# A change to a kernel

A Trainium2 kernel in raw Bass for eight cores. Each change is traced through the code before it is run; then its result is given, and at the end why.

## The inputs

From the reference program:

~~~python
kernel_name = 'mk_recurrent_d1_jaxref_1024_8ab2b6'
def setup_inputs(seed: int = 0):
    np.random.seed(seed)
    _w = jnp.asarray
    def _L0_attn_setup():
        import jax, jax.numpy as jnp
        import numpy as np
        D_MODEL = 1024
        NUM_HEADS = 16
        D_K = D_MODEL // NUM_HEADS
        ROPE_THETA = 10000.0
        def _apply_rope(t):
            S, dk = (t.shape[-2], t.shape[-1])
            inv_freq = 1.0 / ROPE_THETA ** (jnp.arange(0, dk, 2) / dk)
            angles = jnp.outer(jnp.arange(S), inv_freq)
            cos = jnp.repeat(jnp.cos(angles), 2, axis=-1).astype(t.dtype)
            sin = jnp.repeat(jnp.sin(angles), 2, axis=-1).astype(t.dtype)
            t_even = t[..., 0::2]
            t_odd = t[..., 1::2]
            t_rot = jnp.stack([-t_odd, t_even], axis=-1).reshape(t.shape)
            return t * cos + t_rot * sin
        key = jax.random.key(seed)
        kx, kq, kk, kv, ko = jax.random.split(key, 5)
        B, S = (4, 2048)
        std = (2.0 / (D_MODEL + D_MODEL)) ** 0.5
        def w(k):
            return jax.random.truncated_normal(k, -3.0, 3.0, (D_MODEL, D_MODEL), jnp.float32) * std
        return {'x': jax.random.normal(kx, (B, S, D_MODEL), jnp.float32), 'Wq': w(kq), 'Wk': w(kk), 'Wv': w(kv), 'Wo': w(ko)}
    _L0_attn_in = _L0_attn_setup()
    def _L0_ffn_setup():
        import jax, jax.numpy as jnp
        import numpy as np
        B, S, H, F, G = (8, 2048, 1024, 4096, 128)
        EPS = 1e-05
        def _dequant(q, scales, g):
            K, N = q.shape
            w = (q.astype(jnp.float32) - 128.0).reshape(K // g, g, N) * scales[:, None, :]
            return w.reshape(K, N)
        key = jax.random.key(seed)
        ks = jax.random.split(key, 8)
        x = jax.random.normal(ks[0], (B, S, H), dtype=jnp.float32)
        ln_gamma = jnp.ones((H,), jnp.float32)
        ln_beta = jnp.zeros((H,), jnp.float32)
        fc1_q = jax.random.randint(ks[1], (H, F), 0, 256, dtype=jnp.int32)
        fc2_q = jax.random.randint(ks[2], (F, H), 0, 256, dtype=jnp.int32)
        fc1_scales = jax.random.uniform(ks[3], (H // G, F), jnp.float32) * 0.02 + 0.001
        fc2_scales = jax.random.uniform(ks[4], (F // G, H), jnp.float32) * 0.02 + 0.001
        fc1_bias = jax.random.normal(ks[5], (F,), jnp.float32) * 0.02
        fc2_bias = jax.random.normal(ks[6], (H,), jnp.float32) * 0.02
        return {'x': x, 'ln_gamma': ln_gamma, 'ln_beta': ln_beta, 'fc1_q': fc1_q, 'fc1_scales': fc1_scales, 'fc1_bias': fc1_bias, 'fc2_q': fc2_q, 'fc2_scales': fc2_scales, 'fc2_bias': fc2_bias}
    _L0_ffn_in = _L0_ffn_setup()
    _d = {
        "L0_attn_x": _L0_attn_in["x"],
        "L0_attn_Wq": _L0_attn_in["Wq"],
        "L0_attn_Wk": _L0_attn_in["Wk"],
        "L0_attn_Wv": _L0_attn_in["Wv"],
        "L0_attn_Wo": _L0_attn_in["Wo"],
        "L0_ffn_ln_gamma": _L0_ffn_in["ln_gamma"],
        "L0_ffn_ln_beta": _L0_ffn_in["ln_beta"],
        "L0_ffn_fc1_q": _L0_ffn_in["fc1_q"],
        "L0_ffn_fc1_scales": _L0_ffn_in["fc1_scales"],
        "L0_ffn_fc1_bias": _L0_ffn_in["fc1_bias"],
        "L0_ffn_fc2_q": _L0_ffn_in["fc2_q"],
        "L0_ffn_fc2_scales": _L0_ffn_in["fc2_scales"],
        "L0_ffn_fc2_bias": _L0_ffn_in["fc2_bias"],
    }
    _x0 = _d["L0_attn_x"]
    _d["L0_attn_x"] = jax.random.normal(jax.random.fold_in(jax.random.key(seed), 1), (8, 2048, 1024), dtype=_x0.dtype)
    del _x0
    return _d
~~~

## The kernel

This version passes the check below. Parts that the changes do not touch are left out, as marked.

~~~python
import numpy as np
import ml_dtypes
from contextlib import ExitStack
import concourse.bass as bass
import concourse.mybir as mybir
from concourse.bass_utils import run_bass_kernel_spmd
F32 = mybir.dt.float32
BF16 = mybir.dt.bfloat16
I32 = mybir.dt.int32
AF = mybir.ActivationFunctionType
ALU = mybir.AluOpType
AX = mybir.AxisListType
S = 2048
D = 1024
H = 16
DK = 64
F = 4096
NT = S // 128
NCH = D // 128
NFC = F // 128
NP = H // 2
EPS = 1e-5
LN8 = float(np.log(0.125))
BASE = 16896
TOP = 229344
class Eng:
    def __init__(self, sem):
        self.sem = sem
        self.n = 0
        self.items = []
        self.seen = {}
    def do(self, fn):
        self.items.append(fn)
    def tick(self, fn):
        self.n += 1
        self.items.append(lambda e: fn(e).then_inc(self.sem, 1))
        return (self.sem, self.n)
    def wait(self, *toks):
        for tok in toks:
            if tok is None:
                continue
            sem, v = tok
            if self.seen.get(sem.num, 0) >= v:
                continue
            self.seen[sem.num] = v
            self.items.append(lambda e, sem=sem, v=v: e.wait_ge(sem, v))
    def dma(self, slot, out, in_):
        slot.n += 16
        self.items.append(lambda e: e.dma_start(out=out, in_=in_).then_inc(slot.sem, 16))
        return (slot.sem, slot.n)
class Slot:
    def __init__(self, sem):
        self.sem = sem
        self.n = 0
def fap(t, dims, offset=0):
    return bass.AP(t, offset, [[t.shape[1], 128]] + [list(d) for d in dims])
def build_nc():
    nc = bass.Bass("TRN2", target_bir_lowering=False)
    nc.sbuf_base = TOP
    x_d = nc.dram_tensor("x", [S, D], F32, kind="ExternalInput")
    wq_d = nc.dram_tensor("wq", [NP * 128, D], F32, kind="ExternalInput")
    wk_d = nc.dram_tensor("wk", [NP * 128, D], F32, kind="ExternalInput")
    wv_d = nc.dram_tensor("wv", [D, D], F32, kind="ExternalInput")
    wo_d = nc.dram_tensor("wo", [D, D], F32, kind="ExternalInput")
    gam_d = nc.dram_tensor("ln_gamma", [128, NCH], F32, kind="ExternalInput")
    bet_d = nc.dram_tensor("ln_beta", [128, NCH], F32, kind="ExternalInput")
    q1_d = nc.dram_tensor("fc1_q", [NFC * 128, D], I32, kind="ExternalInput")
    s1_d = nc.dram_tensor("fc1_scales", [NFC, D], F32, kind="ExternalInput")
    b1_d = nc.dram_tensor("fc1_bias", [128, NFC], F32, kind="ExternalInput")
    q2_d = nc.dram_tensor("fc2_q", [F, D], I32, kind="ExternalInput")
    s2_d = nc.dram_tensor("fc2_scales", [NFC, D], F32, kind="ExternalInput")
    b2_d = nc.dram_tensor("fc2_bias", [D], F32, kind="ExternalInput")
    ths_d = nc.dram_tensor("ths", [128, S], F32, kind="ExternalInput")
    thc_d = nc.dram_tensor("thc", [128, S], F32, kind="ExternalInput")
    idn_d = nc.dram_tensor("ident", [128, 128], F32, kind="ExternalInput")
    msk_d = nc.dram_tensor("cmask", [128, 128], F32, kind="ExternalInput")
    out_d = nc.dram_tensor("out", [S, D], F32, kind="ExternalOutput")
    y_d = nc.dram_tensor("y_spill", [8 * 128, NFC * 256], BF16, kind="Internal")
    w1_d = nc.dram_tensor("w1_deq", [NFC * 128, D], BF16, kind="Internal")
    w2_d = nc.dram_tensor("w2_deq", [F, D], BF16, kind="Internal")
    g2_d = nc.dram_tensor("g2_row", [16, 128], F32, kind="Internal")
    def at(name, cols, dt, off):
        return nc.alloc_sbuf_tensor_at(name, [128, cols], dt, offset=off).ap().tensor
    pos = [BASE]
    def const(name, cols, dt, size):
        off = pos[0]
        pos[0] += (cols * size + 31) // 32 * 32
        return at(name, cols, dt, off)
    gam = const("gam", NCH, F32, 4)
    bet = const("bet", NCH, F32, 4)
    b1 = const("b1", NFC, F32, 4)
    b2h = const("b2h", D, F32, 4)
    idn = const("idn", 128, BF16, 2)
    idn_f = const("idn_f", 128, F32, 4)
    msk = const("msk", 128, BF16, 2)
    ones64 = const("ones64", 64, BF16, 2)
    hsel = const("hsel", 32, BF16, 2)
    ones_row = const("ones_row", 128, BF16, 2)
    mv = const("mv", 2 * NT, F32, 4)
    bst = const("bst", 24, F32, 4)
    r1 = const("r1", NT, F32, 4)
    lnv = const("lnv", NT, F32, 4)
    g2t = const("g2t", NT, F32, 4)
    g2b = const("g2b", 128, F32, 4)
    eps = const("eps", 1, F32, 4)
    ln8 = const("ln8", 1, F32, 4)
    nm = const("nm", 2, F32, 4)
    nm2 = const("nm2", 4, F32, 4)
    stb = const("stb", 2, BF16, 2)
    negub = const("negub", NP, F32, 4)
    def region(size):
        off = pos[0]
        pos[0] += size
        assert pos[0] <= TOP, pos[0]
        return off
    RA, RB, RC = region(32768), region(32768), region(32768)
    RD = region(16384)
    RE = region(20480)
    RF = region(12288)
    RG = region(18432)
    RH = region(8192)
    RI = region(8192)
    RK = region(20480)
    xn = at("xn", NCH * S, BF16, RA)
    v_tm = at("v_tm", NT * D, BF16, RB)
    o_fm = at("o_fm", NP * S, BF16, RC)
    qb = [[at(f"qk{i}{j}", S, BF16, RD + 8192 * i + 4096 * j) for j in range(2)] for i in range(2)]
    raw = [at(f"raw{j}", S, BF16, RE + 4096 * j) for j in range(2)]
    swp = [at(f"swp{j}", S, BF16, RE + 8192 + 4096 * j) for j in range(2)]
    sq = at("sq", S, BF16, RE + 16384)
    pbuf = [at(f"pb{i}", 1024, BF16, RF + 2048 * i) for i in range(6)]
    linv = [at(f"linv{i}", 512, F32, RG + 2048 * i) for i in range(2)]
    wqk = [[at(f"wqk{i}{j}", 1024, BF16, RH + 4096 * i + 2048 * j) for j in range(2)] for i in range(2)]
    cos_t = at("cos_t", S, BF16, RI)
    sin_t = at("sin_t", S, BF16, RI + 4096)
    dq_at = [(RK, RK + 8192, RK + 16384), (RK + 4096, RK + 12288, RK + 18432), (RG + 4096, RG + 8192, RG + 12288)]
    dqi = [at(f"dqi{i}", 1024, I32, dq_at[i][0]) for i in range(3)]
    dqs = [at(f"dqs{i}", 1024, F32, dq_at[i][1]) for i in range(3)]
    dqo = [at(f"dqo{i}", 1024, BF16, dq_at[i][2]) for i in range(3)]
    xbuf = [at(f"xbuf{i}", D, F32, RK + 4096 * i) for i in range(4)]
    xnb = [at(f"xnb{i}", D, BF16, RK + 16384 + 2048 * i) for i in range(2)]
    wv = [at(f"wv{p}", NCH * 256, BF16, RC + 4096 * (4 + p)) for p in range(4)]
    ths = at("ths_sb", S, F32, RG)
    thc = at("thc_sb", S, F32, RG + 8192)
    g2_rep = at("g2_rep", S, BF16, RI)
    w2a = at("w2a", 16 * D, BF16, RB)
    w2b = at("w2b", 16 * D, BF16, RD)
    w1t = [at(f"w1t{i}", D, BF16, RH + 2048 * i) for i in range(4)]
    yst = [at(f"yst{i}", S, BF16, RF + 4096 * i) for i in range(3)]
    wo = at("wo_sb", NCH * D, BF16, RG)
    ybuf = [at("ybuf0", NFC * 256, BF16, RK), at("ybuf1", NFC * 256, BF16, RA),
            at("ybuf2", NFC * 256, BF16, RA + 16384)]
    xt = [at(f"xt{i}", D, F32, RI + 4096 * i) for i in range(2)]
    tf = [at(f"tf{i}", D, F32, RF + 4096 * i) for i in range(2)]
    with ExitStack() as es:
        def sem(name):
            return es.enter_context(nc.semaphore(name))
        PE, VE, SC, GP, SP = (Eng(sem(n)) for n in ("cPE", "cVE", "cSC", "cGP", "cSP"))
        def slot(name):
            return Slot(sem(name))
        ps = [es.enter_context(nc.psum_tensor(f"ps{i}", [128, 1024], F32)) for i in range(4)]
        fb = [ps[3][:, 0:512], ps[3][:, 512:1024]]
        sl_c, sl_cp, sl_cm = slot("sC"), slot("sCP"), slot("sCM")
        sl_x = [slot(f"sX{i}") for i in range(4)]
        sl_th = slot("sTH")
        sl_wv = [slot(f"sWV{i}") for i in range(4)]
        sl_w = [slot(f"sW{i}") for i in range(2)]
        sl_sw = [slot(f"sSW{i}") for i in range(2)]
        sl_dl = [slot(f"sDL{i}") for i in range(3)]
        sl_ds = [slot(f"sDS{i}") for i in range(3)]
        sl_g, sl_gr = slot("sG"), slot("sGR")
        sl_w1 = [slot(f"sW1{i}") for i in range(4)]
        sl_w2 = slot("sW2")
        sl_wo = slot("sWO")
        sl_ys = [slot(f"sYS{i}") for i in range(3)]
        sl_y = [slot(f"sY{i}") for i in range(3)]
        sl_xt = [slot(f"sXT{i}") for i in range(2)]
        sl_o = [slot(f"sO{i}") for i in range(2)]
        now = [0]
        put_off = []
        heavy = [False]
        def later(n, fn):
            put_off.append((now[0] + n, fn))
        def step():
            now[0] += 1
            heavy[0] = False
            due = [p for p in put_off if p[0] <= now[0]]
            for p in due:
                put_off.remove(p)
            for p in due:
                p[1]()
        t_c = None
# ... lines 193 to 200 left out
        GP.wait(t_eps)
        GP.do(lambda e: e.memset(hsel[0:64, 0:1], 1.0))
        t_gp0 = GP.tick(lambda e: e.memset(hsel[64:128, 1:2], 1.0))
        def load_wqk(m, wait=None):
            GP.wait(wait)
            GP.dma(sl_w[m % 2], wqk[m % 2][0][:], wq_d[128 * m:128 * (m + 1), :])
            return GP.dma(sl_w[m % 2], wqk[m % 2][1][:], wk_d[128 * m:128 * (m + 1), :])
        t_wqk = {0: load_wqk(0)}
        t_x = {0: (sl_x[0].sem, 16)}
        t_xn, t_T, t_ev, t_ag, t_r1 = {}, {}, {}, {}, {}
        def load_x(t):
            if t >= 4:
                SP.wait(t_xn[t - 4])
            t_x[t] = SP.dma(sl_x[t % 4], xbuf[t % 4][:], x_d[128 * t:128 * (t + 1), :])
        def stats(t):
            xb = xbuf[t % 4]
            o = 12 * (t % 2)
            VE.wait(t_x[t])
            VE.do(lambda e: e.bn_stats(bst[:, o:o + 6], xb[:, 0:512]))
            tok = VE.tick(lambda e: e.bn_stats(bst[:, o + 6:o + 12], xb[:, 512:1024]))
            VE.wait(tok)
            t_ag[t] = VE.tick(lambda e: e.bn_aggr(mv[:, 2 * t:2 * t + 2], bst[:, o:o + 12]))
            SC.wait(t_ag[t], t_eps)
            tok = SC.tick(lambda e: e.activation(lnv[:, t:t + 1], mv[:, 2 * t + 1:2 * t + 2], AF.Ln,
                                                 bias=eps[:, 0:1]))
            SC.wait(tok)
            t_r1[t] = SC.tick(lambda e: e.activation(r1[:, t:t + 1], lnv[:, t:t + 1], AF.Exp, scale=-0.5))
        def norm(t):
            xb, xo = xbuf[t % 4], xnb[t % 2]
            VE.wait(t_r1[t], t_T.get(t - 2))
            t_xn[t] = VE.tick(lambda e: e.tensor_scalar(
                xo[:], xb[:], mv[:, 2 * t:2 * t + 1], r1[:, t:t + 1], ALU.subtract, ALU.mult))
        def transp(t):
            xo = xnb[t % 2]
            pt = fb[t % 2].bitcast(BF16)
            PE.wait(t_xn[t], t_idn, t_ev.get(t - 2))
            for fc in range(NCH):
                fn = (lambda fc: lambda e: e.transpose(
                    pt[:, 128 * fc:128 * (fc + 1)], xo[:, 128 * fc:128 * (fc + 1)], idn[:]))(fc)
                if fc < NCH - 1:
                    PE.do(fn)
                else:
                    t_T[t] = PE.tick(fn)
            SC.wait(t_T[t])
            t_ev[t] = SC.tick(lambda e: e.activation(
                fap(xn, [[S, NCH], [1, 128]], offset=128 * t),
                pt.rearrange("p (a b) -> p a b", b=128), AF.Copy))
        f_free = {0: None, 1: None}
        f_next = [0]
        t_raw, t_sq, t_nq, t_swap, t_rope = {}, {}, {}, {}, {}
        t_sqf = [None]
        t_last_s = {}
        t_unit = {}
        t_wv, t_v, t_vmm = {}, {}, {}
        t_nm, t_neg, t_row, t_stb, t_trn = {}, {}, {}, {}, {}
        def take_bank():
            b = f_next[0] % 2
            f_next[0] += 1
            PE.wait(f_free[b])
            return b
        def unit(m, j, tg, bank=None, free=None):
            state = {}
            def one(fc):
                if fc == 0:
                    if bank is None:
                        state["b"] = take_bank()
                        state["p"] = fb[state["b"]]
                    else:
                        PE.wait(free)
                        state["p"] = bank
                    PE.wait(t_wqk[m], t_ev[4 * tg + 3])
                p = state["p"]
                w = wqk[m % 2][j]
                fn = (lambda e: e.matmul(p, w[:, 128 * fc:128 * (fc + 1)],
                                         xn[:, S * fc + 512 * tg:S * fc + 512 * (tg + 1)],
                                         start=(fc == 0), stop=(fc == NCH - 1)))
                if fc < NCH - 1:
                    PE.do(fn)
                    return
                tok = PE.tick(fn)
                t_unit[(m, j, tg)] = tok
                VE.wait(tok, t_rope.get((m - 1, j)))
                t_raw[(m, j, tg)] = VE.tick(lambda e: e.tensor_copy(raw[j][:, 512 * tg:512 * (tg + 1)], p))
                if bank is None:
                    f_free[state["b"]] = t_raw[(m, j, tg)]
                if tg == 3:
                    swap(m, j)
                    square(m, j)
                    later(3, lambda: rope(m, j))
                    if j == 1 and m + 2 < NP:
                        t_wqk[m + 2] = load_wqk(m + 2, tok)
            return [(1.0, (lambda fc: lambda: one(fc))(fc)) for fc in range(NCH)]
        def load_wv(p):
            t_wv[p] = GP.dma(sl_wv[p], fap(wv[p], [[256, NCH], [1, 256]]),
                             bass.AP(wv_d, 256 * p, [[D, 128], [128 * D, NCH], [1, 256]]))
        def v_unit(p, t2, bank=None, free=None):
            state = {}
            def one(u, fc):
                t = 2 * t2 + u
                if (u, fc) == (0, 0):
                    if bank is None:
                        state["b"] = take_bank()
                        state["p"] = fb[state["b"]]
                    else:
                        PE.wait(free)
                        state["p"] = bank
                    PE.wait(t_wv[p], t_ev[2 * t2 + 1])
                z = state["p"]
                fn = (lambda e: e.matmul(
                    z[:, 256 * u:256 * (u + 1)], xn[:, S * fc + 128 * t:S * fc + 128 * (t + 1)],
                    wv[p][:, 256 * fc:256 * (fc + 1)], start=(fc == 0), stop=(fc == NCH - 1)))
                if (u, fc) != (1, NCH - 1):
                    PE.do(fn)
                    return
                tok = PE.tick(fn)
                t_vmm[p] = tok
                VE.wait(tok)
                t_v[(p, t2)] = VE.tick(lambda e: e.tensor_copy(
                    fap(v_tm, [[D, 2], [1, 256]], offset=2 * D * t2 + 256 * p),
                    z.rearrange("p (a b) -> p a b", b=256)))
                if bank is None:
                    f_free[state["b"]] = t_v[(p, t2)]
            return [(0.5, (lambda u, fc: lambda: one(u, fc))(u, fc)) for u in range(2) for fc in range(NCH)]
        def swap(m, j):
            SP.wait(t_raw[(m, j, 3)], t_rope.get((m - 1, j)))
            for a, b in ((0, 32), (32, 0), (64, 96), (96, 64)):
                t_swap[(m, j)] = SP.dma(sl_sw[j], swp[j][a:a + 32, :], raw[j][b:b + 32, :])
        def square(m, j):
            VE.wait(t_raw[(m, j, 3)], t_sqf[0])
            t_sq[(m, j)] = VE.tick(lambda e: e.tensor_mul(sq[:], raw[j][:], raw[j][:]))
        def norm_mm(m, j):
            b = take_bank()
            PE.wait(t_sq[(m, j)], t_gp0)
            for tg in range(4):
                fn = (lambda tg: lambda e: e.matmul(
                    ps[3][32 * tg:32 * (tg + 1), 512 * b:512 * (b + 1)], hsel[:],
                    sq[:, 512 * tg:512 * (tg + 1)], start=True, stop=True,
                    tile_position=(0, 32 * tg), skip_group_check=True))(tg)
                if tg < 3:
                    PE.do(fn)
                else:
                    tok = PE.tick(fn)
            t_sqf[0] = tok
            VE.wait(tok)
            if j == 0:
                VE.wait(t_trn.get(m - 1))
            t_nm[(m, j)] = VE.tick(lambda e: e.reduce_max(nm[:, j:j + 1], fb[b], axis=AX.X))
            f_free[b] = t_nm[(m, j)]
        def bound_rows(m):
            b = take_bank()
            PE.wait(t_nm[(m, 0)], t_nm[(m, 1)], t_c)
            PE.do(lambda e: e.transpose(ps[3][0:1, 512 * b:512 * b + 128], nm[:, 0:1], idn_f[:]))
            tok = PE.tick(lambda e: e.transpose(ps[3][0:1, 512 * b + 128:512 * b + 256], nm[:, 1:2], idn_f[:]))
            t_trn[m] = tok
            VE.wait(tok)
            tok = VE.tick(lambda e: e.reduce_max(
                nm2[0:1, 0:2], ps[3][0:1, 512 * b:512 * b + 256].rearrange("p (a b) -> p a b", b=128), axis=AX.X))
            f_free[b] = tok
            VE.wait(tok)
            tok = VE.tick(lambda e: e.tensor_scalar(
                nm2[0:1, 2:3], nm2[0:1, 0:1], nm2[0:1, 1:2], 1e-18, ALU.mult, ALU.max))
            SC.wait(tok, t_gp0)
            tok = SC.tick(lambda e: e.activation(nm2[0:1, 3:4], nm2[0:1, 2:3], AF.Ln))
            SC.wait(tok)
            tok = SC.tick(lambda e: e.activation(nm2[0:1, 2:3], nm2[0:1, 3:4], AF.Exp, scale=0.5,
                                                 bias=ln8[0:1, 0:1]))
            VE.wait(tok)
            t_stb[m] = VE.tick(lambda e: e.tensor_scalar(
                stb[0:1, 0:1], nm2[0:1, 2:3], 1.0, -1.0, ALU.add, ALU.mult))
        def bound_bc(m):
            b = take_bank()
            PE.wait(t_stb[m])
            tok = PE.tick(lambda e: e.matmul(fb[b][:, 0:1], ones_row[0:1, :], stb[0:1, 0:1], start=True, stop=True))
            VE.wait(tok)
            t_neg[m] = VE.tick(lambda e: e.tensor_copy(negub[:, m:m + 1], fb[b][:, 0:1]))
            f_free[b] = t_neg[m]
        def rope(m, j):
            def by_sin():
                heavy[0] = True
                VE.wait(t_swap[(m, j)], t_cos)
                VE.do(lambda e: e.tensor_mul(swp[j][:], swp[j][:], sin_t[:]))
            def by_cos():
                heavy[0] = True
                tok = VE.tick(lambda e: e.tensor_mul(raw[j][:], raw[j][:], cos_t[:]))
                later(max(1, 7 + 20 * (m - 1) - now[0]), lambda: add(tok))
            def add(tok):
                heavy[0] = True
                VE.wait(tok, t_last_s.get(m - 2))
                t_rope[(m, j)] = VE.tick(lambda e: e.tensor_add(qb[m % 2][j][:], raw[j][:], swp[j][:]))
            by_sin()
            later(1, by_cos)
        for t in range(1, 4):
            load_x(t)
        load_c = [(idn_f, idn_d[:]), (gam, gam_d[:]), (bet, bet_d[:]), (b1, b1_d[:]),
                  (b2h, bass.AP(b2_d, 0, [[0, 128], [1, D]]))]
        t_cos = None
        stats(0)
        for t in range(NT):
            if t + 1 < NT:
                stats(t + 1)
            norm(t)
            if t + 4 < NT:
                load_x(t + 4)
            transp(t)
            if t == 2:
                GP.wait(t_x[3])
                load_wv(0)
            if t == 11:
                for dst, src in load_c:
                    t_c = SP.dma(sl_c, dst[:], src)
                SP.dma(sl_th, thc[:], thc_d[:])
                t_th = SP.dma(sl_th, ths[:], ths_d[:])
            if t % 4 == 3:
                tg = t // 4
                def first_qk(j):
                    for _, fn in unit(0, j, tg, bank=ps[2][:, 512 * j:512 * (j + 1)], free=t_raw.get((0, j, tg - 1))):
                        fn()
                first_qk(0)
                for k in range(2):
                    t2 = 2 * tg + k
                    for _, fn in v_unit(0, t2, bank=ps[k][:, 0:512], free=t_v.get((0, t2 - 2))):
                        fn()
                if tg == 3:
                    for b in range(2):
                        f_free[b] = t_ev[NT - 2 + b]
                    norm_mm(0, 0)
                first_qk(1)
        t_g2t = [None]
        def g2_chain():
            VE.wait(t_c, t_r1[NT - 1])
            tok = VE.tick(lambda e: e.tensor_mul(g2t[:], r1[:], r1[:]))
            VE.wait(tok)
            tok = VE.tick(lambda e: e.tensor_mul(g2t[:], g2t[:], fap(mv, [[2, NT]], offset=1)))
            SC.wait(tok)
            tok = SC.tick(lambda e: e.activation(lnv[:], g2t[:], AF.Ln, bias=eps[:, 0:1]))
            SC.wait(tok)
            tok = SC.tick(lambda e: e.activation(g2t[:], lnv[:], AF.Exp, scale=-0.5))
            t_g2t[0] = tok
            VE.do(lambda e: e.tensor_scalar_mul(b2h[:], b2h[:], 0.5))
        def g2_row():
            b = take_bank()
            PE.wait(t_g2t[0], t_c)
            tok = PE.tick(lambda e: e.transpose(ps[3][0:16, 512 * b:512 * b + 128], g2t[:, 0:16], idn_f[:]))
            VE.wait(tok)
            tok = VE.tick(lambda e: e.tensor_copy(g2b[0:16, :], ps[3][0:16, 512 * b:512 * b + 128]))
            f_free[b] = tok
            SP.wait(tok)
            t_row[0] = SP.dma(sl_g, g2_d[:], g2b[0:16, :])
        g2_chain()
        SC.wait(t_th)
        SC.do(lambda e: e.activation(cos_t[:], thc[:], AF.Sin))
        t_cos = SC.tick(lambda e: e.activation(sin_t[:], ths[:], AF.Sin))
        GP.wait(t_x[NT - 1])
        load_wv(1)
        t_wqk[1] = load_wqk(1)
        for p in range(2, 4):
            load_wv(p)
        order = [("v", 1, range(0, 2)), ("q", 1, None), ("q", 2, None), ("v", 1, range(2, 8)), ("q", 3, None), ("q", 4, None),
                 ("v", 2, range(8)), ("q", 5, None), ("q", 6, None), ("v", 3, range(8)), ("q", 7, None)]
        extra = [(4.0, (1.0, lambda: norm_mm(0, 1))),
                 (9.0, (0.2, lambda: bound_rows(0))), (17.0, (0.1, lambda: bound_bc(0))),
                 (26.0, (0.1, lambda: g2_row()))]
        units = []
        at_pos = 0.0
        for what, m, part in order:
            if what == "q":
                extra.append((at_pos + 38, (1.0, (lambda m: lambda: norm_mm(m, 0))(m))))
                extra.append((at_pos + 70, (1.0, (lambda m: lambda: norm_mm(m, 1))(m))))
                extra.append((at_pos + 76, (0.2, (lambda m: lambda: bound_rows(m))(m))))
                extra.append((at_pos + 84, (0.1, (lambda m: lambda: bound_bc(m))(m))))
                for j in range(2):
                    for tg in range(4):
                        units += unit(m, j, tg)
            else:
                for t2 in part:
                    units += v_unit(m, t2)
# ... lines 477 to 479 left out
        while units or extra:
            if extra and (extra[0][0] <= at_pos or not units):
# ... lines 482 to 484 left out
                else:
                    fill.append(extra.pop(0)[1])
            else:
                fill.append(units.pop(0))
                at_pos += fill[-1][0]
        filled = [0.0]
        def fill_to(target):
            while fill and filled[0] + 0.5 * fill[0][0] <= target:
                cost, fn = fill.pop(0)
                filled[0] += cost
                fn()
        total = sum(c for c, _ in fill)
        lead = 33.0
        fill_to(15.0)
        for _ in range(6):
            step()
        fill_to(lead)
        jobs = [(0, c) for c in range(NFC)] + [(1, c) for c in range(NFC)]
        n_att = 48
        t_dl, t_dv, t_ds = {}, {}, {}
        on_set = {}
        t_free0 = [t_xn[NT - 1], t_T[NT - 1], t_T[NT - 2], t_cos]
        def dq_set(k):
            return k % 3 if k < n_att else k % 2
        def dq_load(k):
            w, c = jobs[k]
            qd, sd = ((q1_d, s1_d), (q2_d, s2_d))[w]
            i = dq_set(k)
            if i in on_set:
                SP.wait(t_dv[on_set[i]])
            else:
                SP.wait(*t_free0)
            on_set[i] = k
            SP.dma(sl_dl[i], dqi[i][:], qd[128 * c:128 * (c + 1), :])
            t_dl[k] = SP.dma(sl_dl[i], dqs[i][:], bass.AP(sd, c * D, [[0, 128], [1, D]]))
        t_dso = {}
        def dq_do(k, dst=None):
            i = dq_set(k)
            out = dqo[i][:] if dst is None else dst
            VE.wait(t_dl[k], *t_free0)
            if dst is None:
                VE.wait(t_dso.get(i))
            t_dv[k] = VE.tick(lambda e: e.scalar_tensor_tensor(
                out, dqi[i][:], -128.0, dqs[i][:], ALU.add, ALU.mult))
        def dq_store(k):
            w, c = jobs[k]
            i = dq_set(k)
            SP.wait(t_dv[k])
            t_ds[k] = SP.dma(sl_ds[i], (w1_d, w2_d)[w][128 * c:128 * (c + 1), :], dqo[i][:])
            t_dso[i] = t_ds[k]
        def dq_next(k):
            dq_do(k)
            def after():
                dq_store(k)
                if k + 3 < n_att:
                    dq_load(k + 3)
            later(1, after)
# ... lines 542 to 548 left out
        def scores(m, qg, kt):
# ... lines 550 to 553 left out
            qa, ka = qb[m % 2]
            PE.wait(t_rope[(m, 0)], t_rope[(m, 1)], t_exp_bank[half])
            if m == 0 and kt < 2:
                PE.wait(t_v[(0, 6)], t_v[(0, 7)])
            for jj in range(2):
                r = 64 * jj
# ... lines 560 to 569 left out
        def probs(m, qg, kt, tok):
# ... lines 571 to 577 left out
            p = pbuf[u]
            SC.wait(tok, t_neg[m], t_pfree.get(u))
            tok = SC.tick(lambda e: e.activation(
                fap(p, [[512, 2], [1, n]], offset=off), fap(z, [[512, 2], [1, n]], offset=off),
# ... lines 582 to 584 left out
        def mask(m, qg, kt):
            off = 128 * (kt - 4 * qg)
            p = pbuf[slot_of[(m, qg, kt)]]
            VE.wait(t_p[(m, qg, kt)], t_msk)
            t_p[(m, qg, kt)] = VE.tick(lambda e: e.tensor_mul(
                fap(p, [[512, 2], [1, 128]], offset=off), fap(p, [[512, 2], [1, 128]], offset=off),
                fap(msk, [[0, 2], [1, 128]])))
        def values(m, qg, c):
            K = 4 * qg + 4
            PE.wait(t_v[(m // 2, c)])
            for what in range(2):
                for kt in (2 * c, 2 * c + 1):
# ... lines 597 to 616 left out
        def group_end(m, qg, tok):
            g = 4 * m + qg
            i = g % 2
            SC.wait(tok, t_o.get(g - 2))
            t_bank[1] = SC.tick(lambda e: e.activation(linv[i][:], ps[2][:, 512:1024], AF.Ln))
            SC.wait(t_bank[1])
            t_li = SC.tick(lambda e: e.activation(linv[i][:], linv[i][:], AF.Exp, scale=-1.0))
            def scale():
                VE.wait(t_li)
                if m >= 4:
                    VE.wait(t_vmm[m - 4])
                t_o[g] = VE.tick(lambda e: e.tensor_mul(
                    o_fm[:, S * m + 512 * qg:S * m + 512 * (qg + 1)], ps[2][:, 0:512], linv[i][:]))
                t_bank[0] = t_o[g]
            at_next.append(scale)
        kinds = []
        for m in range(NP):
            for qg in range(4):
                for c in range(2 * qg + 2):
                    w = 1.8 if c == 2 * qg + 1 else 3.0 if c == 2 * qg else 3.2
                    kinds.append((m, qg, c, w + (5.5 if c == 0 else 0.5 if c == 1 else 0.0)))
        last_fill = 20 * (NP - 1) - 7
        weight = sum(k[3] for k in kinds[:last_fill])
        t_h = {}
        t_g2 = [None]
        def load_g2():
            GP.wait(t_row[0], t_rope[(NP - 1, 1)])
            t_g2[0] = GP.dma(sl_gr, g2_rep[:], bass.AP(g2_d, 0, [[0, 128], [1, S]]))
        def make_h(fc):
            VE.wait(t_g2[0], t_c, t_unit[(NP - 1, 1, 3)])
            tok = VE.tick(lambda e: e.tensor_mul(xn[:, S * fc:S * (fc + 1)], xn[:, S * fc:S * (fc + 1)], g2_rep[:]))
            VE.wait(tok)
            t_h[fc] = VE.tick(lambda e: e.tensor_scalar(
                xn[:, S * fc:S * (fc + 1)], xn[:, S * fc:S * (fc + 1)], gam[:, fc:fc + 1], bet[:, fc:fc + 1],
                ALU.mult, ALU.add))
        t_w1, t_c1 = {}, {}
        def load_w1(f):
            if f < 4:
                SP.wait(t_unit[(NP - 1, 1, 3)])
            else:
                SP.wait(t_c1[f - 4])
            if f < 3:
                SP.wait(t_ds[NFC - 1], t_ds[NFC - 2], t_ds[NFC - 3])
            t_w1[f] = SP.dma(sl_w1[f % 4], w1t[f % 4][:], w1_d[128 * f:128 * (f + 1), :])
# ... lines 661 to 702 left out
        for fn in at_next:
# ... lines 704 to 717 left out
        for f in range(NFC):
# ... lines 719 to 737 left out
            for tg in range(4):
# ... lines 739 to 744 left out
                for fc in range(NCH):
# ... lines 746 to 753 left out
                    else:
                        tok = PE.tick(fn)
                SC.wait(tok, t_ys.get(f - 3), t_c)
                if f < 3:
                    SC.wait(t_att)
                t_ring[k] = SC.tick((lambda k, f, tg: lambda e: e.activation(
                    yst[f % 3][:, 512 * tg:512 * (tg + 1)], ring[k], AF.Silu, bias=b1[:, f:f + 1]))(k, f, tg))
# ... lines 761 to 766 left out
        def load_y(g):
            i = g % 3
            if g == 0:
                SP.wait(t_dv[len(jobs) - 1])
            elif g < 3:
                SP.wait(t_c1[NFC - 1])
            else:
                SP.wait(t_z[2 * (g - 3) + 1])
            SP.wait(t_ys[NFC - 1], t_ys[NFC - 2], t_ys[NFC - 3])
            t_y[g] = SP.dma(sl_y[i], ybuf[i][:], y_d[128 * g:128 * (g + 1), :])
        def load_xt(t):
            SP.wait(t_fin.get(t - 2), t_h[NCH - 1])
            t_xt[t] = SP.dma(sl_xt[t % 2], xt[t % 2][:], x_d[128 * t:128 * (t + 1), :])
        def out_proj(t):
            z = ps[2 - 2 * (t % 2)]
            PE.wait(t_wo, t_o[31], t_s_free.get(t - 2), t_bank[0], t_bank[1], t_ring[2], t_ring[3], t_ring[0], t_ring[1])
            for hf in range(2):
                for fc in range(NCH):
# ... lines 785 to 792 left out
        def fc2(t):
            g, i = t // 2, (t // 2) % 3
            z = ps[3 - 2 * (t % 2)]
            sp = ps[2 - 2 * (t % 2)]
            PE.wait(t_y[g], t_w2, t_dv[len(jobs) - 1], t_z_free.get(t - 2), f_free[0], f_free[1])
            u = t % 2
            xx, ff = xt[u], tf[u]
            VE.wait(t_xt[t], t_o_out.get(t - 2), t_ys[NFC - 1], t_ys[NFC - 2], t_ys[NFC - 3])
            tok = VE.tick(lambda e: e.tensor_scalar(ff[:], xx[:], mv[:, 2 * t:2 * t + 1], r1[:, t:t + 1],
                                                    ALU.subtract, ALU.mult))
            VE.wait(tok)
            t_tf = VE.tick(lambda e: e.tensor_add(ff[:], ff[:], b2h[:]))
            for hf in range(2):
# ... lines 806 to 821 left out
                t_z_free[t] = tok
                SC.wait(tok)
                t_g = SC.tick((lambda lo, hi: lambda e: e.activation(ff[:, lo:hi], ff[:, lo:hi], AF.Silu))(lo, hi))
                VE.wait(t_g, t_sd[t])
# ... lines 826 to 839 left out
        for t in range(NT):
# ... lines 841 to 845 left out
            if t % 2 == 1 and t // 2 + 3 < 8:
                load_y(t // 2 + 3)
        SP.wait(t_o_out[NT - 2], t_o_out[NT - 1])
        with nc.Block("main_block") as blk:
            blk.sync(lambda e: [f(e) for f in SP.items])
# ... lines 851 to 855 left out
_CONST_CACHE = {}
def _constants():
# ... lines 858 to 862 left out
    def wrap(a):
        a = (a + np.pi) % (2 * np.pi) - np.pi
        return np.clip(a, -3.1415925, 3.1415925).astype(np.float32)
    s = wrap(ang)
    _CONST_CACHE.update(
        ths=np.concatenate([-s, s, -s, s], axis=0),
        thc=np.tile(wrap(ang + np.pi / 2), (4, 1)),
# ... lines 870 to 879 left out
    def pairs(w):
        w = np.asarray(w, np.float32)[:, c["wperm"]].reshape(NCH, 128, NP, 128)
        return np.ascontiguousarray(w.transpose(2, 1, 0, 3).reshape(NP * 128, D))
# ... lines 883 to 904 left out
~~~

## The check

Each version is built for the chip and then run in the instruction-level simulator with its race detector on. The run must end, and the outputs must be finite and agree with the reference within bounds. A version can fail by a data race, a semaphore race, a deadlock, NaN or inf, wrong values, a read of memory that it has not written, or a refusal by the build. The simulator fills memory that was never written with NaN and refuses most reads of bytes that still belong to an earlier tile.

## Change 1, to the kernel above

~~~diff
--- before.py
+++ after.py
@@ -100,6 +100,7 @@
     bst = const("bst", 24, F32, 4)
     r1 = const("r1", NT, F32, 4)
     lnv = const("lnv", NT, F32, 4)
+    nb = const("nb", NT, F32, 4)
     g2t = const("g2t", NT, F32, 4)
     g2b = const("g2b", 128, F32, 4)
     eps = const("eps", 1, F32, 4)
@@ -137,7 +138,9 @@
     dqi = [at(f"dqi{i}", 1024, I32, dq_at[i][0]) for i in range(3)]
     dqs = [at(f"dqs{i}", 1024, F32, dq_at[i][1]) for i in range(3)]
     dqo = [at(f"dqo{i}", 1024, BF16, dq_at[i][2]) for i in range(3)]
-    xbuf = [at(f"xbuf{i}", D, F32, RK + 4096 * i) for i in range(4)]
+    xbuf = ([at(f"xbuf{i}", D, F32, RK + 4096 * i) for i in range(4)]
+            + [at(f"xbuf{i + 4}", D, F32, RC + 4096 * i) for i in range(4)])
+    sqb = at("sqb", S, BF16, RF)
     xnb = [at(f"xnb{i}", D, BF16, RK + 16384 + 2048 * i) for i in range(2)]
     wv = [at(f"wv{p}", NCH * 256, BF16, RC + 4096 * (4 + p)) for p in range(4)]
     ths = at("ths_sb", S, F32, RG)
@@ -161,7 +164,8 @@
         ps = [es.enter_context(nc.psum_tensor(f"ps{i}", [128, 1024], F32)) for i in range(4)]
         fb = [ps[3][:, 0:512], ps[3][:, 512:1024]]
         sl_c, sl_cp, sl_cm = slot("sC"), slot("sCP"), slot("sCM")
-        sl_x = [slot(f"sX{i}") for i in range(4)]
+        sl_x = [slot(f"sX{i}") for i in range(8)]
+        sl_s0 = [slot(f"sS0{i}") for i in range(4)]
         sl_th = slot("sTH")
         sl_wv = [slot(f"sWV{i}") for i in range(4)]
         sl_w = [slot(f"sW{i}") for i in range(2)]
@@ -209,11 +213,11 @@
         t_x = {0: (sl_x[0].sem, 16)}
         t_xn, t_T, t_ev, t_ag, t_r1 = {}, {}, {}, {}, {}
         def load_x(t):
-            if t >= 4:
-                SP.wait(t_xn[t - 4])
-            t_x[t] = SP.dma(sl_x[t % 4], xbuf[t % 4][:], x_d[128 * t:128 * (t + 1), :])
+            if t >= 8:
+                SP.wait(t_xn[t - 8])
+            t_x[t] = SP.dma(sl_x[t % 8], xbuf[t % 8][:], x_d[128 * t:128 * (t + 1), :])
         def stats(t):
-            xb = xbuf[t % 4]
+            xb = xbuf[t % 8]
             o = 12 * (t % 2)
             VE.wait(t_x[t])
             VE.do(lambda e: e.bn_stats(bst[:, o:o + 6], xb[:, 0:512]))
@@ -226,10 +230,13 @@
             SC.wait(tok)
             t_r1[t] = SC.tick(lambda e: e.activation(r1[:, t:t + 1], lnv[:, t:t + 1], AF.Exp, scale=-0.5))
         def norm(t):
-            xb, xo = xbuf[t % 4], xnb[t % 2]
-            VE.wait(t_r1[t], t_T.get(t - 2))
-            t_xn[t] = VE.tick(lambda e: e.tensor_scalar(
-                xo[:], xb[:], mv[:, 2 * t:2 * t + 1], r1[:, t:t + 1], ALU.subtract, ALU.mult))
+            xb, xo = xbuf[t % 8], xnb[t % 2]
+            VE.wait(t_r1[t])
+            tok = VE.tick(lambda e: e.tensor_scalar(
+                nb[:, t:t + 1], mv[:, 2 * t:2 * t + 1], r1[:, t:t + 1], -1.0, ALU.mult, ALU.mult))
+            SC.wait(tok, t_T.get(t - 2))
+            t_xn[t] = SC.tick(lambda e: e.activation(
+                xo[:], xb[:], AF.Identity, bias=nb[:, t:t + 1], scale=r1[:, t:t + 1]))
         def transp(t):
             xo = xnb[t % 2]
             pt = fb[t % 2].bitcast(BF16)
@@ -241,6 +248,8 @@
                     PE.do(fn)
                 else:
                     t_T[t] = PE.tick(fn)
+        def to_xn(t):
+            pt = fb[t % 2].bitcast(BF16)
             SC.wait(t_T[t])
             t_ev[t] = SC.tick(lambda e: e.activation(
                 fap(xn, [[S, NCH], [1, 128]], offset=128 * t),
@@ -293,7 +302,7 @@
         def load_wv(p):
             t_wv[p] = GP.dma(sl_wv[p], fap(wv[p], [[256, NCH], [1, 256]]),
                              bass.AP(wv_d, 256 * p, [[D, 128], [128 * D, NCH], [1, 256]]))
-        def v_unit(p, t2, bank=None, free=None):
+        def v_unit(p, t2, bank=None, free=None, put=None):
             state = {}
             def one(u, fc):
                 t = 2 * t2 + u
@@ -314,12 +323,17 @@
                     return
                 tok = PE.tick(fn)
                 t_vmm[p] = tok
-                VE.wait(tok)
-                t_v[(p, t2)] = VE.tick(lambda e: e.tensor_copy(
-                    fap(v_tm, [[D, 2], [1, 256]], offset=2 * D * t2 + 256 * p),
-                    z.rearrange("p (a b) -> p a b", b=256)))
-                if bank is None:
-                    f_free[state["b"]] = t_v[(p, t2)]
+                def out():
+                    VE.wait(tok)
+                    t_v[(p, t2)] = VE.tick(lambda e: e.tensor_copy(
+                        fap(v_tm, [[D, 2], [1, 256]], offset=2 * D * t2 + 256 * p),
+                        z.rearrange("p (a b) -> p a b", b=256)))
+                    if bank is None:
+                        f_free[state["b"]] = t_v[(p, t2)]
+                if put is None:
+                    out()
+                else:
+                    put(out)
             return [(0.5, (lambda u, fc: lambda: one(u, fc))(u, fc)) for u in range(2) for fc in range(NCH)]
         def swap(m, j):
             SP.wait(t_raw[(m, j, 3)], t_rope.get((m - 1, j)))
@@ -330,17 +344,19 @@
             t_sq[(m, j)] = VE.tick(lambda e: e.tensor_mul(sq[:], raw[j][:], raw[j][:]))
         def norm_mm(m, j):
             b = take_bank()
+            src = sqb if (m, j) == (0, 1) else sq
             PE.wait(t_sq[(m, j)], t_gp0)
             for tg in range(4):
                 fn = (lambda tg: lambda e: e.matmul(
                     ps[3][32 * tg:32 * (tg + 1), 512 * b:512 * (b + 1)], hsel[:],
-                    sq[:, 512 * tg:512 * (tg + 1)], start=True, stop=True,
+                    src[:, 512 * tg:512 * (tg + 1)], start=True, stop=True,
                     tile_position=(0, 32 * tg), skip_group_check=True))(tg)
                 if tg < 3:
                     PE.do(fn)
                 else:
                     tok = PE.tick(fn)
-            t_sqf[0] = tok
+            if src is sq:
+                t_sqf[0] = tok
             VE.wait(tok)
             if j == 0:
                 VE.wait(t_trn.get(m - 1))
@@ -382,49 +398,104 @@
             def by_cos():
                 heavy[0] = True
                 tok = VE.tick(lambda e: e.tensor_mul(raw[j][:], raw[j][:], cos_t[:]))
-                later(max(1, 7 + 20 * (m - 1) - now[0]), lambda: add(tok))
+                later(max(1, 1 + 20 * (m - 1) - now[0]), lambda: add(tok))
             def add(tok):
                 heavy[0] = True
                 VE.wait(tok, t_last_s.get(m - 2))
                 t_rope[(m, j)] = VE.tick(lambda e: e.tensor_add(qb[m % 2][j][:], raw[j][:], swp[j][:]))
             by_sin()
             later(1, by_cos)
-        for t in range(1, 4):
+        for t in range(1, 8):
             load_x(t)
         load_c = [(idn_f, idn_d[:]), (gam, gam_d[:]), (bet, bet_d[:]), (b1, b1_d[:]),
                   (b2h, bass.AP(b2_d, 0, [[0, 128], [1, D]]))]
         t_cos = None
-        stats(0)
-        for t in range(NT):
-            if t + 1 < NT:
-                stats(t + 1)
-            norm(t)
-            if t + 4 < NT:
-                load_x(t + 4)
-            transp(t)
+        t_c = None
+        t_s0 = {}
+        def qk0(j, tg):
+            p = ps[2][:, 512 * j:512 * (j + 1)]
+            PE.wait(t_wqk[0], t_ev[4 * tg + 3], t_raw.get((0, j, tg - 1)))
+            for fc in range(NCH):
+                fn = (lambda fc: lambda e: e.matmul(
+                    p, wqk[0][j][:, 128 * fc:128 * (fc + 1)], xn[:, S * fc + 512 * tg:S * fc + 512 * (tg + 1)],
+                    start=(fc == 0), stop=(fc == NCH - 1)))(fc)
+                if fc < NCH - 1:
+                    PE.do(fn)
+                else:
+                    tok = PE.tick(fn)
+            t_unit[(0, j, tg)] = tok
+        def raw0(j, tg):
+            VE.wait(t_unit[(0, j, tg)])
+            t_raw[(0, j, tg)] = VE.tick(lambda e: e.tensor_copy(
+                raw[j][:, 512 * tg:512 * (tg + 1)], ps[2][:, 512 * j:512 * (j + 1)]))
+            SP.wait(t_raw[(0, j, tg)])
+            for a, b in ((0, 32), (32, 0), (64, 96), (96, 64)):
+                t_s0[tg] = SP.dma(sl_s0[tg], swp[j][a:a + 32, 512 * tg:512 * (tg + 1)],
+                                  raw[j][b:b + 32, 512 * tg:512 * (tg + 1)])
+        def rope0(tg):
+            lo, hi = 512 * tg, 512 * (tg + 1)
+            for j in range(2):
+                dst = (sq, sqb)[j]
+                VE.wait(t_raw[(0, j, tg)])
+                t_sq[(0, j)] = VE.tick((lambda j, dst: lambda e: e.tensor_mul(
+                    dst[:, lo:hi], raw[j][:, lo:hi], raw[j][:, lo:hi]))(j, dst))
+            VE.wait(t_s0[tg], t_cos)
+            toks = []
+            for j in range(2):
+                VE.do((lambda j: lambda e: e.tensor_mul(swp[j][:, lo:hi], swp[j][:, lo:hi], sin_t[:, lo:hi]))(j))
+                toks.append(VE.tick((lambda j: lambda e: e.tensor_mul(
+                    raw[j][:, lo:hi], raw[j][:, lo:hi], cos_t[:, lo:hi]))(j)))
+            for j in range(2):
+                VE.wait(toks[j])
+                t_rope[(0, j)] = VE.tick((lambda j: lambda e: e.tensor_add(
+                    qb[0][j][:, lo:hi], raw[j][:, lo:hi], swp[j][:, lo:hi]))(j))
+        def v0(t2, put):
+            for _, fn in v_unit(0, t2, bank=ps[t2 % 2][:, 0:512], free=t_v.get((0, t2 - 2)), put=put):
+                fn()
+        for t in range(NT + 2):
+            step()
+            if t < NT:
+                stats(t)
+            if 1 <= t <= NT:
+                norm(t - 1)
+                transp(t - 1)
+            if t >= 2:
+                to_xn(t - 2)
+            if 7 < t + 1 < NT:
+                load_x(t + 1)
             if t == 2:
                 GP.wait(t_x[3])
                 load_wv(0)
-            if t == 11:
+            if t == 8:
+                SP.dma(sl_th, thc[:], thc_d[:])
+                t_th = SP.dma(sl_th, ths[:], ths_d[:])
+            if t == 12:
+                SC.wait(t_th)
+                SC.do(lambda e: e.activation(cos_t[:], thc[:], AF.Sin))
+                t_cos = SC.tick(lambda e: e.activation(sin_t[:], ths[:], AF.Sin))
                 for dst, src in load_c:
                     t_c = SP.dma(sl_c, dst[:], src)
-                SP.dma(sl_th, thc[:], thc_d[:])
-                t_th = SP.dma(sl_th, ths[:], ths_d[:])
-            if t % 4 == 3:
-                tg = t // 4
-                def first_qk(j):
-                    for _, fn in unit(0, j, tg, bank=ps[2][:, 512 * j:512 * (j + 1)], free=t_raw.get((0, j, tg - 1))):
-                        fn()
-                first_qk(0)
-                for k in range(2):
-                    t2 = 2 * tg + k
-                    for _, fn in v_unit(0, t2, bank=ps[k][:, 0:512], free=t_v.get((0, t2 - 2))):
-                        fn()
-                if tg == 3:
-                    for b in range(2):
-                        f_free[b] = t_ev[NT - 2 + b]
-                    norm_mm(0, 0)
-                first_qk(1)
+            tg, k = divmod(t - 5, 4)
+            if 0 <= tg < 3:
+                if k < 2:
+                    qk0(k, tg)
+                    later(1, (lambda k, tg: lambda: raw0(k, tg))(k, tg))
+                else:
+                    v0(2 * tg + k - 2, lambda out: later(1, out))
+                if k == 3:
+                    later(2 if tg > 0 else 4, (lambda tg: lambda: rope0(tg))(tg))
+        while put_off:
+            step()
+        for j in range(2):
+            qk0(j, 3)
+        for k in range(2):
+            v0(6 + k, lambda out: later(1, out))
+        for j in range(2):
+            raw0(j, 3)
+        step()
+        for b in range(2):
+            f_free[b] = t_ev[NT - 2 + b]
+        now[0] = 0
         t_g2t = [None]
         def g2_chain():
             VE.wait(t_c, t_r1[NT - 1])
@@ -447,19 +518,17 @@
             SP.wait(tok)
             t_row[0] = SP.dma(sl_g, g2_d[:], g2b[0:16, :])
         g2_chain()
-        SC.wait(t_th)
-        SC.do(lambda e: e.activation(cos_t[:], thc[:], AF.Sin))
-        t_cos = SC.tick(lambda e: e.activation(sin_t[:], ths[:], AF.Sin))
         GP.wait(t_x[NT - 1])
         load_wv(1)
         t_wqk[1] = load_wqk(1)
+        t_wqk[2] = load_wqk(2, t_unit[(0, 1, 3)])
         for p in range(2, 4):
             load_wv(p)
         order = [("v", 1, range(0, 2)), ("q", 1, None), ("q", 2, None), ("v", 1, range(2, 8)), ("q", 3, None), ("q", 4, None),
                  ("v", 2, range(8)), ("q", 5, None), ("q", 6, None), ("v", 3, range(8)), ("q", 7, None)]
-        extra = [(4.0, (1.0, lambda: norm_mm(0, 1))),
-                 (9.0, (0.2, lambda: bound_rows(0))), (17.0, (0.1, lambda: bound_bc(0))),
-                 (26.0, (0.1, lambda: g2_row()))]
+        extra = [(8.0, (1.0, lambda: norm_mm(0, 0))), (16.0, (1.0, lambda: norm_mm(0, 1))),
+                 (24.0, (0.2, lambda: bound_rows(0))), (32.0, (0.1, lambda: bound_bc(0))),
+                 (40.0, (0.1, lambda: g2_row()))]
         units = []
         at_pos = 0.0
         for what, m, part in order:
@@ -494,10 +563,9 @@
                 filled[0] += cost
                 fn()
         total = sum(c for c, _ in fill)
-        lead = 33.0
-        fill_to(15.0)
-        for _ in range(6):
-            step()
+        lead = 36.0
+        fill_to(8.0)
+        rope0(3)
         fill_to(lead)
         jobs = [(0, c) for c in range(NFC)] + [(1, c) for c in range(NFC)]
         n_att = 48
@@ -623,6 +691,7 @@
             t_li = SC.tick(lambda e: e.activation(linv[i][:], linv[i][:], AF.Exp, scale=-1.0))
             def scale():
                 VE.wait(t_li)
+                VE.wait(t_xn[NT - 1])
                 if m >= 4:
                     VE.wait(t_vmm[m - 4])
                 t_o[g] = VE.tick(lambda e: e.tensor_mul(
~~~

### Trace

**Step 1. Hunks in order.**
- Adds const `nb` (64 bytes).
- `xbuf` grows to eight buffers, 4..7 at RC..RC+16384. Adds `sqb` at RF (4096 bytes).
- `sl_x` becomes 8 slots. Adds four slots `sl_s0`.
- `load_x` and `stats` use index t % 8.
- `norm` moves to ScalarE, with VectorE producing `nb`.
- `transp` is split, and `to_xn` does the evacuation.
- `v_unit` gains `put`. `norm_mm` may read `sqb`.
- `by_cos` delays `add` by a different count.
- The prologue loop is rewritten with `qk0`, `raw0`, `rope0`, `v0`, and `later`/`step`.
- The Sin activations move into the loop at `t == 12`, and the theta loads to `t == 8`.
- `load_wqk(2)` is explicit. `extra` positions, `lead` and the first fill change.
- `scale` waits on `t_xn[NT - 1]`.

**Step 2. Space.** The constants before the change sum to 6880 bytes from 16896, giving 23776. The regions sum to 202752, giving 226528. With `nb` the total is 226592, and TOP is 229344. It fits.

**Step 3. Does xbuf 4..7 collide in RC?** The buffers cover RC+0..16383. `wv[0]` begins at RC+16384, so `load_wv(0)` is clear. `o_fm` for m = 0..3 lies on those bytes, and its first writer now has `VE.wait(t_xn[NT - 1])`. The last reader of any `xbuf` is the ScalarE `norm`, and its token for t=15 covers all earlier ones on that queue. `VE.wait(t_li)`, just before that line, already closes it, since `t_li` is a later ScalarE token.

**Step 4. Reuse of xbuf.** `load_x(8)` is issued at t=7 and waits on `t_xn[0]`, a ScalarE token. That instruction waited on the VectorE `nb` token, which waited on `t_r1[0]`, itself behind `t_ag[0]`, so the bn_stats reads are also finished. The slot moves from 16 to 32 only after 16 has been awaited. The last load, t=15, is issued at t=14 and waits on `t_xn[7]`. Ordered.

**Step 5. Is the new norm safe on ScalarE?** It reads `r1` as `scale`, written on the same engine, and a queue alone does not make that read safe. `VE.wait(t_r1[t])` precedes the `nb` tick, and `SC.wait(tok, t_T.get(t - 2))` follows it, so the write has completed. `nb` is awaited through the same token. Both are `[128,1]` pointer operands, which the Trainium skill's ScalarE page allows for scale and bias. Overwriting `xnb[t % 2]` waits for the transpose two tiles back.

**Step 6. Transposes and evacuation.** At loop t, `transp(t-1)` waits on `t_ev[t-3]`, set by `to_xn(t-3)` at loop t-1. At t=5 `to_xn(3)` runs before `qk0(0,0)` asks for `t_ev[3]`; at t=13 `to_xn(11)` precedes the use of `t_ev[11]`. Each transpose writes the bank opposite to the one ScalarE is reading, or waits for it. No cycle appears: ScalarE's `r1[t]` needs `t_ag[t]`, which needs only the load.

**Step 7. The qk and v banks.** `qk0(0,1)` at t=9 waits on `t_raw[(0,0,0)]`, set by `raw0` at t=6. `v0(0)` runs at t=7, its copy at t=8, and `v0(2)` at t=11 takes `free=t_v[(0,0)]`. After the loop, `while put_off: step()` drains the copies, so `v0(6)` finds `t_v[(0,4)]`. Each `sl_s0[tg]` receives eight DMAs. Both `raw0` calls precede `rope0(tg)`, so the awaited value is the full 128.

**Step 8. When does rope0(0) run, and what is `t_cos` then?** `step()` opens each loop trip, so inside trip t `now[0]` is t+1.
- `tg, k = divmod(t - 5, 4)` gives (0, 3) at t=8, where `now[0]` is 9.
- `later(2 if tg > 0 else 4, ...)` stores the due value 13.
- At t=12 the opening `step()` sets `now[0]` to 13, and `p[0] <= now[0]` holds, so `rope0(0)` is emitted at the start of trip 12.
- `t_cos` is set only further down the same trip, under `if t == 12:`. At the call it still holds the `t_cos = None` placed before the loop.

`rope0` evaluates `VE.wait(t_s0[tg], t_cos)` at emission time, and `Eng.wait` skips a token that is None. The VectorE multiplies by `sin_t[:, 0:512]` and `cos_t[:, 0:512]` therefore carry no wait on the Sin activations.

**Step 9. Could the Sin activations still run first?** On ScalarE they follow trip 12's `stats(12)`, whose line is `SC.wait(t_ag[t], t_eps)`. `t_ag[12]` is a VectorE tick emitted after `rope0(0)` on the same in-order queue. ScalarE thus cannot reach Sin until VectorE has passed the multiplies. The read comes before the write on every schedule. It is also ordered against that write, through `t_ag[12]`, so it is neither a race nor a deadlock.

**Step 10. What is in those bytes?** `cos_t` and `sin_t` are at RI and RI+4096. `g2_rep` and `xt` also use RI, but only in later phases; no printed prologue line other than the Sin activations writes RI. Lines 193 to 200 are left out, and nothing printed suggests that they write the tables, since Sin is their writer. The simulator holds NaN there. `swp` and `raw` columns 0..511 become NaN, the add puts NaN in `qb[0][0]` and `qb[0][1]`, and scores for m=0 take them in. Norms are not affected, because `sq` and `sqb` read `raw` before the cos multiply.

**Step 11. The other ropes.** `rope0(1)` is queued at t=12, where `now[0]` is 13, with due 15, so it runs at t=14 with `t_cos` set. `rope0(2)` is queued at t=16 and runs at t=18's step in the drain. `rope0(3)` follows `fill_to(8.0)`. Only tg=0 is hit.

**Step 12. Remaining places.** `sqb` overlays `pbuf[0]` and `pbuf[1]`; probs wait on `t_neg[m]`, which for m=0 lies behind `norm_mm(0, 1)`. The first fill executes sixteen v matmuls of 0.5, reaching 8.0; `norm_mm(0, 0)` of cost 1.0 would need 8.5, so it comes after `rope0(3)` and sees the final `t_sq`. `load_wqk(2)` waits on `t_unit[(0,1,3)]`, the last reader of that buffer. These close.

**Step 13. Weighing.** One fault stands and is certain: the first query group's rotary multiply reads the sin and cos tables before anything has written them. Since the simulator supplies NaN for such bytes rather than refusing them, the likely form is NaN on the way; the report could also name the unwritten read itself.

Verdict before the run: it produces NaN or inf (chance of passing: 4 in 100).

### Result

The version read memory that it had not written, or went out of bounds.

~~~text
RuntimeError: Attempt to read data for sbuf tensor sin_t_91 (id: 54) accessed memory that's uninitialized
~~~

## Trying a fix

Steps 8 to 10 found this. The message's `sin_t_91` is the `sin_t` read in `rope0(0)`, emitted by the opening `step()` of trip 12 while `t_cos` is still None; the id 54 adds only the tensor's number. Due 9 + 5 = 14 puts the call after the Sin tick.

~~~diff
--- before.py
+++ after.py
@@ -484,5 +484,5 @@
                     v0(2 * tg + k - 2, lambda out: later(1, out))
                 if k == 3:
-                    later(2 if tg > 0 else 4, (lambda tg: lambda: rope0(tg))(tg))
+                    later(2 if tg > 0 else 5, (lambda tg: lambda: rope0(tg))(tg))
         while put_off:
             step()
~~~

`rope0(0)` is now emitted as trip 13 opens, so its wait holds the real `t_cos`. Sin depends only on work emitted up to trip 12, so no cycle arises. Later ropes keep trips 14 and 18, columns stay disjoint, and no space changes. The remaining risk is a second fault hidden by the early stop, perhaps one resting on left-out lines such as the initial bank tokens of attention. Chance of passing: 84 in 100.

The patched version passed the check.

The run confirms that emitting `rope0(0)` one trip later removes the unwritten read and that no second fault appears in the check; the patched version was not run on a chip. It cures the fault, because the wait on `t_cos` is now really issued. The forecast's "trips 14 and 18" is off: the loop ends with trip 17, and `rope0(2)` is emitted in the drain.

## Why change 1 failed

The deciding rule comes from the code: a token is captured when the wait is emitted, and `if tok is None: continue` drops the wait without a word. Before the change, `rope` was first called after both Sin activations had been emitted and `t_cos` assigned, so the wait on `t_cos` in `rope` held a real token.

On a chip the same order would multiply by leftover SBUF contents and likely give wrong scores for the first head pair (not run); the engine order in the code settles that.

The trace in hindsight. Step 8 decided the case and step 9 showed that the read precedes the write on every schedule; the result agrees with both, and the patched version shows that nothing else needed changing for the check. Three statements are false, and the verdict named NaN or inf where the run reported an unwritten read. Step 6 says that `t_ag[t]` "needs only the load"; it also stands behind the earlier work on the VectorE queue, as step 9 uses for `t_ag[12]`, and from t=8 the load itself waits on `t_xn[t - 8]`. Still, no cycle follows. Step 7 says that after the loop `while put_off: step()` "drains the copies"; the copy of `v0(4)` is emitted in trip 16 and that of `v0(5)` in trip 17, so the drain emits only `rope0(2)`, though `v0(6)` does find `t_v[(0,4)]`. The third is in step 13, "the simulator supplies NaN for such bytes rather than refusing them". The run refused the first read of `sin_t`, so the NaN path of step 10 was never reached; step 13 did allow that the report might name the unwritten read. Step 10 guessed that the left-out lines 193 to 200 do not write the tables; the message settles that for `sin_t`.

To carry over. Where a builder emits instructions through delayed callbacks and its `wait` skips None, compute the trip in which each callback fires and check that every token it needs for a write that it depends on has been assigned by then, including the order within that trip.
